# A change to a kernel

A Trainium2 kernel in raw Bass. Each change is traced through the code before it is run; then its result is given, and at the end why.

## The inputs

The reference program's inputs, by name, type and shape:

~~~text
x: float32 [4, 512, 256]
ctx_1024: float32 [4, 1601, 256]
mask_S2_ik0: int32 [1601]
L0_xattn_qkv_w: float32 [768, 256]
L0_xattn_proj_w: float32 [256, 256]
L0_xattn_proj_b: float32 [256]
L0_ffn_ln1_g: float32 [256]
L0_ffn_ln1_b: float32 [256]
L0_ffn_w_qkv: float32 [256, 768]
L0_ffn_b_qkv: float32 [768]
L0_ffn_w_o: float32 [256, 256]
L0_ffn_b_o: float32 [256]
L0_ffn_ln2_g: float32 [256]
L0_ffn_ln2_b: float32 [256]
L0_ffn_gate_w: float32 [256, 8]
L0_ffn_gate_b: float32 [8]
L0_ffn_W1: float32 [8, 256, 1024]
L0_ffn_b1: float32 [8, 1024]
L0_ffn_W2: float32 [8, 1024, 256]
L0_ffn_b2: float32 [8, 256]
~~~

## The kernel

This version passes the check below. Parts that the changes do not touch are left out, as marked.

~~~python
from contextlib import ExitStack
import numpy as np
import concourse.bass as bass
from concourse import mybir
P = 128
F32 = mybir.dt.float32
F32R = mybir.dt.float32r
I32 = mybir.dt.int32
U32 = mybir.dt.uint32
ALU = mybir.AluOpType
ACT = mybir.ActivationFunctionType
AX = mybir.AxisListType.X
PASSES = ((1, 0), (0, 1), (0, 0))
def xattn_moe_kernel(nc, x, ctx_in, mask, qkv_w, proj_w, proj_b, ln1_g, ln1_b, w_qkv, b_qkv, w_o, b_o,
                     ln2_g, ln2_b, gate_w, gate_b, W1, b1, W2, b2, out):
    B, S, D = x.shape
    M = ctx_in.shape[1]
    E, _, DFF = W1.shape
    DC = D // P
    NT = S // P
    MT = -(-M // P)
    ML = M - (MT - 1) * P
    MG = -(-M // 512)
    H = 16
    DK = D // H
    HG = H // 4
    FT = DFF // P
    NB = B * NT
    XSCALE = float(D // 8) ** -0.5
    SSCALE = float(DK) ** -0.5
    EPS = 1e-5
    def mrows(t):
        return P if t < MT - 1 else ML
    def mcols(g):
        return min(512, M - 512 * g)
    def bcast_rows(v, n):
        return v.rearrange("(a n) -> a n", a=1).to_broadcast([P, n])
    with ExitStack() as keep:
        def sb(name, shape, dt=F32, stack=keep):
            return stack.enter_context(nc.sbuf_tensor(name, shape, dt))
        PS = keep.enter_context(nc.psum_tensor("banks", [P, 8, 512], F32))
        def bank(i):
            return PS[:, i, :]
# ... lines 44 to 48 left out
        Wqkv_s = sb("w_qkv_s", [P, 2, DC, 3 * D], F32R)
# ... lines 50 to 58 left out
        bqk_col = sb("bqk_col", [P, 2 * DC])
        mask01 = sb("mask01", [P, MT])
        pile = sb("pile", [P, 2, 2, 4, P], F32R)
        ones_at = sb("ones_at", [P, 1])
        b1_col = sb("b1_col", [P, E * FT])
        tri = sb("before", [P, P])
# ... lines 65 to 67 left out
        x1_rows = nc.dram_tensor("x1_rows", (NB * P, D), F32).ap()
        x2_rows = nc.dram_tensor("x2_rows", (NB * P, D), F32).ap()
        BT = 2 * P
        BODY = 8
        NBLK = -(-(2 * NB * P // BT + E - 1) // BODY) * BODY
        sorted_in = nc.dram_tensor("sorted_in", ((NBLK + 2) * BT, D), F32).ap()
        sorted_out = nc.dram_tensor("sorted_out", (NBLK * BT, D), F32).ap()
        zeroed = keep.enter_context(nc.semaphore("zeroed"))
        ZR = (NBLK + 2) * BT // P
        ZC = ZR // 4
        def clear(sems):
            for s in sems:
                nc.sync.sem_clear(s)
            nc.all_engine_barrier()
        def semaphores(stack, names):
            made = {n: stack.enter_context(nc.semaphore(n)) for n in names.split()}
            return made, list(made.values())
        def chain(eng, sem):
            count = [0]
            def step(ins):
                count[0] += 1
                ins.then_inc(sem, 1)
                eng.wait_ge(sem, count[0])
            return step
        def product(pe, out_ap, lhsT, rhs, k_chunks, first=True, last=True):
            n = 0
            for k in range(k_chunks):
                for a, b in PASSES:
                    ins = pe.matmul(out_ap, lhsT(a, k), rhs(b, k), start=first and n == 0,
                                    stop=last and n == 3 * k_chunks - 1)
                    n += 1
            return ins
# ... lines 100 to 210 left out
        with ExitStack() as bs:
# ... lines 212 to 229 left out
            def inverse_root(pool, stats_ready, rstd_ready, n):
                pool.wait_ge(stats_ready, n)
                pool.tensor_tensor(rstd[:, :], veps[:, :], halves[:, 0:NT], ALU.pow).then_inc(rstd_ready, 1)
            with nc.Fori(0, B) as b:
                with ExitStack() as st:
# ... lines 235 to 256 left out
                    with nc.Block() as block:
                        @block.sync
                        def _(sp):
                            sp.dma_start(xq[:, :, :], xb.rearrange("(t p) d -> p t d", p=P)).then_inc(s["xq_in"], 16)
                            sp.dma_start(cn[:, 0:MT - 1, :], cb[0:(MT - 1) * P, :].rearrange("(t p) d -> p t d", p=P))\
                                .then_inc(s["ctx_in"], 16)
                            sp.dma_start(cn[0:ML, MT - 1, :], cb[(MT - 1) * P:M, :]).then_inc(s["ctx_in"], 16)
                            sp.dma_start(xr[:, :, :].rearrange("p (c r) d -> p c r d", r=2),
                                         xb.rearrange("(c p r) d -> p c r d", p=P, r=2)).then_inc(s["xr_in"], 16)
                            sp.wait_ge(s["xr_in"], 16)
                        @block.gpsimd
                        def _(pool):
                            inverse_root(pool, s["stats"], s["inv"], 1)
                            pool.wait_ge(s["ctx_in"], 32)
                            for t in range(MT):
                                m = mrows(t)
                                pool.tensor_scalar(cm[0:m, 0, t, :], cn[0:m, t, :], mask01[0:m, t:t + 1], None,
                                                   ALU.mult).then_inc(s["cm_hi"], 1)
                            pool.wait_ge(s["xr_in"], 16)
                            for t in range(NT):
                                pool.tensor_tensor(xr[:, t, :], xr[:, t, :], pb_row[:, :], ALU.add).then_inc(s["xr_ready"], 1)
                        @block.tensor
                        def _(pe):
# ... lines 280 to 301 left out
                            def scores(t):
                                if t:
                                    pe.wait_ge(s["p_ready"], t)
                                for g in range(MG):
                                    w = mcols(g) + mcols(g) % 2
                                    ins = product(pe, PS[:, g, 0:w], lambda a, k: qT[:, a, k, t * P:(t + 1) * P],
                                                  lambda a, k: cT[:, a, k, g * 512:g * 512 + w], DC)
                                ins.then_inc(s["s_ps"], 1)
                            def turn_probs(t):
                                pe.wait_ge(s["p_ready"], t + 1)
                                for g in range(MG):
                                    n = t * MG + g
                                    if n >= 2:
                                        pe.wait_ge(s["pT_lo"], n - 1)
                                    for i in range(4 * g, min(4 * g + 4, MT)):
                                        m = mrows(i)
                                        o = (i - 4 * g) * P
                                        ins = pe.transpose(PS[0:m, 4 + n % 2, o:o + P], pr[:, i * P:i * P + m],
                                                           ident[:, :])
                                    ins.then_inc(s["pT_ps"], 1)
# ... lines 322 to 348 left out
                            for r in range(2):
                                pe.wait_ge(s["t_lo"], r + 1)
                                for c in range(DC):
                                    product(pe, PS[:, 2 * r + c, 0:D],
                                            lambda a, k: WvT_s[:, a, k, c * P:(c + 1) * P],
                                            lambda a, k: tT[:, a, r, k * D:(k + 1) * D], DC).then_inc(s["y_ps"], 1)
                        @block.scalar
                        def _(act):
                            def round_off(src, dst, ready, n, done):
                                act.wait_ge(ready, n)
                                act.activation(dst, src, ACT.Copy).then_inc(done, 1)
                            for n, (g, c) in enumerate(groups):
                                w = mcols(g)
# ... lines 362 to 366 left out
                            def exp(t):
                                act.wait_ge(s["s_max"], t + 1)
                                if t:
                                    act.wait_ge(s["pT_ps"], MG * t)
                                act.activation(pr[:, :], PS[:, 0:MG, :].rearrange("p g n -> p (g n)")[:, 0:M],
                                               ACT.Exp, bias=nb[:, t:t + 1], scale=XSCALE,
                                               accum_out=rs[:, t:t + 1]).then_inc(s["p_ready"], 1)
                            exp(0)
                            for t in range(NT):
# ... lines 376 to 388 left out
                                act.activation(ac[:, 0, t, :], PS[:, 6 + t % 2, 0:D], ACT.Copy,
                                               scale=ri[:, t:t + 1]).then_inc(s["ac_hi"], 1)
                            for r in range(2):
                                round_off(bank(4 + r), tT[:, 0, r, :], s["t_ps"], r + 1, s["t_hi"])
                        @block.vector
                        def _(dve):
# ... lines 395 to 398 left out
                            dve.engine_nop().then_inc(s["xn_ready"], 1)
                            def remainder(src, hi, lo, ready, n, done):
                                dve.wait_ge(ready, n)
                                dve.tensor_tensor(lo, src, hi.bitcast(F32), ALU.subtract).then_inc(done, 1)
                            for n, (g, c) in enumerate(groups):
                                w = mcols(g)
# ... lines 405 to 411 left out
                            def row_max(t):
                                dve.wait_ge(s["s_ps"], t + 1)
                                own(dve.tensor_reduce(mx[:, t:t + 1],
                                                      PS[:, 0:MG, :].rearrange("p g n -> p (g n)")[:, 0:M], AX, ALU.max))
                                dve.tensor_scalar(nb[:, t:t + 1], mx[:, t:t + 1], -XSCALE, None, ALU.mult)\
                                    .then_inc(s["s_max"], 1)
                            row_max(0)
                            for t in range(MT):
# ... lines 420 to 425 left out
                            for t in range(NT):
                                for g in range(MG):
# ... lines 428 to 430 left out
                                    remainder(PS[0:m, 4 + n % 2, 0:k * P],
                                              pT[0:m, 0, 4 * g:4 * g + k, :].rearrange("p t n -> p (t n)"),
                                              pT[0:m, 1, 4 * g:4 * g + k, :].rearrange("p t n -> p (t n)"),
                                              s["pT_hi"], n + 1, s["pT_lo"])
                                dve.wait_ge(s["p_ready"], t + 1)
                                dve.reciprocal(ri[:, t:t + 1], rs[:, t:t + 1]).then_inc(s["ac_inv"], 1)
                                if t + 1 < NT:
                                    row_max(t + 1)
                                dve.wait_ge(s["ac_hi"], t + 1)
                                dve.scalar_tensor_tensor(out=ac[:, 1, t, :], in0=PS[:, 6 + t % 2, 0:D],
                                                         scalar=ri[:, t:t + 1], in1=ac[:, 0, t, :].bitcast(F32),
                                                         op0=ALU.mult, op1=ALU.subtract).then_inc(s["ac_lo"], 1)
                            for r in range(2):
                                remainder(bank(4 + r), tT[:, 0, r, :],
# ... lines 445 to 452 left out
                with ExitStack() as st:
# ... lines 454 to 463 left out
                    PG = 4
                    pe_ring = 6
                    pb = sb("s_probs", [P, pe_ring, 4, S], stack=st)
                    oT = sb("s_out_t", [P, HG, S], stack=st)
                    rec = sb("s_inv", [P, NT, H], stack=st)
                    on = sb("s_out", [P, NT, D], stack=st)
                    x2 = sb("x2", [P, NT, D], stack=st)
                    oS = hT
                    s, every = semaphores(st, "stats inv hn_ready own hT_ps h32_ready hT_hi hT_lo qk_ps qk_hi qk_lo v_ps v_ready "
                                              "pile_ps q_piled k_piled s_ps s_max m_ps m_hi m_lo m_rows st_ps p_ready pv_done o_ps "
                                              "oT_ready on_ps on_ready oS_ps oS_hi oS_lo x2_ps x2_ready h0_ready h0b stored")
                    LAG = 26
                    UNITS = H * NT
                    def s_unit(i):
                        return i // NT, i % NT
                    def t_unit(j):
                        return j // (4 * NT), (j // 4) % NT, j % 4
                    with nc.Block() as block:
                        @block.sync
                        def _(sp):
                            sp.dma_start(x1_rows[bass.ds(b * S, S), :].rearrange("(t p) d -> p t d", p=P), x1[:, :, :])\
                                .then_inc(s["stored"], 16)
                            for g in range(HG):
                                sp.wait_ge(s["m_lo"], g + 1)
                                for h in range(4):
                                    row = 64 * (h % 2) + 3 * DK
                                    sp.dma_start(Qs[row:row + 2, (4 * g + h) // 2, :].bitcast(F32),
                                                 m2[h:h + 1, g, :, :].bitcast(F32))\
                                        .then_inc(s["m_rows"], 16)
                            for t in range(NT):
                                sp.wait_ge(s["x2_ready"], t + 1)
# ... lines 495 to 497 left out
                        def _(pool):
                            inverse_root(pool, s["stats"], s["inv"], 1)
                            pool.memset(va[:, :, :, DK:32], 1.0)
                            inverse_root(pool, s["stats"], s["inv"], 2)
                            pool.wait_ge(s["h0_ready"], 1)
                            for t in range(NT):
                                pool.tensor_tensor(h0[:, t, :], h0[:, t, :], bo_row[:, :], ALU.add).then_inc(s["h0b"], 1)
                        @block.tensor
                        def _(pe):
                            def turn(src, b0, done):
                                for c in range(DC):
                                    for t in range(NT):
                                        ins = pe.transpose(PS[:, b0 + c, t * P:(t + 1) * P],
                                                           src[:, t, c * P:(c + 1) * P], ident[:, :])
                                    ins.then_inc(done, 1)
                            pe.wait_ge(s["hn_ready"], 1)
                            turn(hn, 0, s["hT_ps"])
                            pe.wait_ge(s["hT_lo"], DC)
                            for n in range(2 * DC):
                                product(pe, bank(2 + n), lambda a, k: Wqkv_s[:, a, k, n * P:(n + 1) * P],
                                        lambda a, k: hT[:, a, k, :], DC).then_inc(s["qk_ps"], 1)
                            for t in range(NT):
                                product(pe, PS[:, (6, 7, 0, 1)[t], 0:D], lambda a, k: hT[:, a, k, t * P:(t + 1) * P],
                                        lambda a, k: Wqkv_s[:, a, k, 2 * D:3 * D], DC).then_inc(s["v_ps"], 1)
                            pe.wait_ge(s["qk_lo"], 2 * DC)
                            for n in range(H):
                                at, q_or_k = n // 2, n % 2
                                if n >= 4:
                                    pe.wait_ge(s[("q_piled", "k_piled")[q_or_k]], at - 1)
                                for part in range(2):
                                    ins = pe.matmul(bank(2 + n % 4), pile[:, q_or_k, part, at % 4, :],
                                                    qk[:, part, q_or_k * DC + at // 4, :], start=part == 0, stop=part == 1)
                                ins.then_inc(s["pile_ps"], 1)
                            pe.wait_ge(s["v_ready"], NT)
                            pe.wait_ge(s["q_piled"], H // 2)
                            pe.wait_ge(s["k_piled"], H // 2)
                            def pv(u):
                                g, kt = u // NT, u % NT
                                pe.wait_ge(s["p_ready"], 4 * u + 4)
                                if kt == 0 and g:
                                    pe.wait_ge(s["oT_ready"], g)
                                for h in range(4):
                                    ins = pe.matmul(PS[32 * h:32 * h + 32, 6, :], va[:, kt, 4 * g + h, :],
                                                    pb[:, u % pe_ring, h, :], start=kt == 0, stop=kt == NT - 1)
                                ins.then_inc(s["pv_done"], 1)
                            for i in range(UNITS + LAG + 8):
                                if i < UNITS:
                                    h, qt = s_unit(i)
                                    r = 64 * (h % 2)
                                    if i >= 3:
                                        pe.wait_ge(s["s_max"], i - 2)
                                    pe.matmul(bank(i % 3), Qs[r:r + 3 * DK, h // 2, qt * P:(qt + 1) * P],
                                              Ks[r:r + 3 * DK, h // 2, :], start=True, stop=True).then_inc(s["s_ps"], 1)
                                if i % 16 == 2 and 1 <= i // 16 <= HG:
                                    g = i // 16 - 1
                                    pe.wait_ge(s["s_max"], 16 * (g + 1))
                                    if g:
                                        pe.wait_ge(s["m_lo"], g)
                                    for qt in range(NT):
                                        ins = pe.transpose(PS[0:4, 7, qt * P:(qt + 1) * P], mx[:, qt, 4 * g:4 * g + 4],
                                                           ident[:, :])
                                    ins.then_inc(s["m_ps"], 1)
                                j = i - LAG
                                if 0 <= j < UNITS:
                                    g, kt, hh = t_unit(j)
                                    h = 4 * g + hh
                                    r = 64 * (h % 2)
                                    if j % 16 == 0:
                                        pe.wait_ge(s["m_rows"], 64 * (g + 1))
                                    if j >= 3:
                                        pe.wait_ge(s["p_ready"], j - 2)
                                    pe.matmul(bank(3 + j % 3), Ks[r:r + 3 * DK + 2, h // 2, kt * P:(kt + 1) * P],
                                              Qs[r:r + 3 * DK + 2, h // 2, :], start=True, stop=True).then_inc(s["st_ps"], 1)
                                u = (j - 6) // 4
                                if j >= 6 and (j - 6) % 4 == 0 and u < UNITS // 4 and u % PG == PG - 1:
                                    for n in range(u - PG + 1, u + 1):
                                        pv(n)
                            pe.wait_ge(s["oT_ready"], HG)
                            for t in range(NT):
                                for g in range(HG):
# ... lines 578 to 582 left out
                            for t in range(NT):
                                product(pe, PS[:, t, 0:D], lambda a, k: oS[:, a, k, t * P:(t + 1) * P],
                                        lambda a, k: Wo_s[:, a, k, :], DC).then_inc(s["x2_ps"], 1)
                        @block.scalar
                        def _(act):
                            for c in range(DC):
                                act.wait_ge(s["hT_ps"], c + 1)
                                act.activation(h32[:, c, :], bank(c), ACT.Identity, bias=cols[:, 1, c:c + 1],
                                               scale=cols[:, 0, c:c + 1]).then_inc(s["h32_ready"], 1)
                                act.wait_ge(s["h32_ready"], c + 1)
                                act.activation(hT[:, 0, c, :], h32[:, c, :], ACT.Copy).then_inc(s["hT_hi"], 1)
                            for n in range(2 * DC):
                                act.wait_ge(s["qk_ps"], n + 1)
                                act.activation(qk[:, 0, n, :], bank(2 + n), ACT.Identity, bias=bqk_col[:, n:n + 1])\
                                    .then_inc(s["qk_hi"], 1)
                            for n in range(1, H, 2):
                                act.wait_ge(s["pile_ps"], n + 1)
                                act.activation(Ks[:, n // 2, :], bank(2 + n % 4), ACT.Identity, bias=ones_at[:, 0:1])\
                                    .then_inc(s["k_piled"], 1)
                            def keep_o(g):
                                act.wait_ge(s["pv_done"], NT * (g + 1))
                                act.activation(oT[:, g, :], bank(6), ACT.Copy).then_inc(s["oT_ready"], 1)
                            def round_max(g):
                                act.wait_ge(s["m_ps"], g + 1)
                                act.activation(m2[:, g, 0, :], PS[0:4, 7, :], ACT.Copy, scale=-1.0).then_inc(s["m_hi"], 1)
                            round_max(0)
                            for j in range(UNITS):
                                if j % 16 == 10 and j // 16 + 1 < HG:
                                    round_max(j // 16 + 1)
                                u = j // 4
                                if j % 4 == 0 and u >= pe_ring:
                                    act.wait_ge(s["pv_done"], u - pe_ring + 1)
                                act.wait_ge(s["st_ps"], j + 1)
                                act.activation(pb[:, u % pe_ring, j % 4, :], bank(3 + j % 3), ACT.Exp, scale=SSCALE)\
                                    .then_inc(s["p_ready"], 1)
                                if j % 16 == 4 and j > 16:
                                    keep_o(j // 16 - 1)
                            keep_o(HG - 1)
                            for c in range(DC):
                                act.wait_ge(s["oS_ps"], c + 1)
                                act.activation(oS[:, 0, c, :], bank(4 + c), ACT.Copy).then_inc(s["oS_hi"], 1)
                        @block.vector
                        def _(dve):
# ... lines 626 to 630 left out
                            def h_lo(n, c):
                                dve.wait_ge(s["hT_hi"], n)
                                dve.tensor_tensor(hT[:, 1, c, :], h32[:, c, :], hT[:, 0, c, :].bitcast(F32), ALU.subtract)\
                                    .then_inc(s["hT_lo"], 1)
                            for c in range(DC):
                                h_lo(c + 1, c)
                            for n in range(2 * DC):
                                dve.wait_ge(s["qk_hi"], n + 1)
                                dve.scalar_tensor_tensor(out=qk[:, 1, n, :], in0=bank(2 + n), scalar=bqk_col[:, n:n + 1],
                                                         in1=qk[:, 0, n, :].bitcast(F32), op0=ALU.add,
                                                         op1=ALU.subtract).then_inc(s["qk_lo"], 1)
                            for t in range(NT):
                                dve.wait_ge(s["v_ps"], t + 1)
                                dve.tensor_tensor(va[:, t, :, 0:DK],
                                                  PS[:, (6, 7, 0, 1)[t], 0:D].rearrange("p (h d) -> p h d", h=H),
                                                  bv_row[:, :].rearrange("p (h d) -> p h d", h=H), ALU.add)\
                                    .then_inc(s["v_ready"], 1)
                            for n in range(0, H, 2):
                                dve.wait_ge(s["pile_ps"], n + 1)
                                dve.tensor_copy(Qs[:, n // 2, :], bank(2 + n % 4)).then_inc(s["q_piled"], 1)
                            def max_lo(g):
                                dve.wait_ge(s["m_hi"], g + 1)
                                dve.scalar_tensor_tensor(out=m2[:, g, 1, :], in0=PS[0:4, 7, :], scalar=-1.0,
                                                         in1=m2[:, g, 0, :].bitcast(F32), op0=ALU.mult,
                                                         op1=ALU.subtract).then_inc(s["m_lo"], 1)
                            for i in range(UNITS):
                                h, qt = s_unit(i)
                                dve.wait_ge(s["s_ps"], i + 1)
                                dve.tensor_reduce(mx[:, qt, h:h + 1], bank(i % 3), AX, ALU.max).then_inc(s["s_max"], 1)
                                if i % 16 == 4 and i > 16:
                                    max_lo(i // 16 - 1)
                            max_lo(HG - 1)
                            for t in range(NT):
                                o = PS[:, t, :].rearrange("p (h d) -> p h d", d=32)
                                dve.wait_ge(s["on_ps"], t + 1)
                                own(dve.reciprocal(rec[:, t, :], o[:, :, DK]))
                                dve.tensor_tensor(on[:, t, :].rearrange("p (h d) -> p h d", h=H), o[:, :, 0:DK],
                                                  rec[:, t, :].unsqueeze(2).to_broadcast([P, H, DK]), ALU.mult)\
# ... lines 669 to 674 left out
                            for t in range(NT):
                                dve.wait_ge(s["x2_ps"], t + 1)
                                dve.tensor_tensor(x2[:, t, :], PS[:, t, 0:D], h0[:, t, :], ALU.add).then_inc(s["x2_ready"], 1)
                    clear(every)
        with ExitStack() as est:
# ... lines 680 to 683 left out
            TT = BT // P
            PIECE = DC * DFF // 4
            def expert_of(sp, j):
                return sp.value_load(block_expert[0:1, bass.ds(j, 1)], min_val=0, max_val=E - 1)
            def load_weights(sp, e, k, w_in):
                sp.dma_start(w1r[:, k % 2], W1[bass.ds(e, 1)].rearrange("a (c p) f -> p (a c) f", p=P)).then_inc(w_in, 16)
                sp.dma_start(w2r[:, k % 2], W2[bass.ds(e, 1)].rearrange("a (c p) d -> p (a c) d", p=P)).then_inc(w_in, 16)
                sp.dma_start(b1c[:, k % 4, :], b1_col[:, bass.ds(e * FT, FT)]).then_inc(w_in, 16)
            def piece(ap, i, n):
                size = DC * DFF // n
                return ap.rearrange("p c f -> p (c f)")[:, i * size:(i + 1) * size]
            def w1_piece(ap, i):
                return ap[:, i % DC, i // DC * (DFF // 2):(i // DC + 1) * (DFF // 2)]
            def w1_high(act, k, i, done):
                act.activation(w1_piece(w1s[:, k % 2, 0], i), w1_piece(w1r[:, k % 2], i), ACT.Copy).then_inc(done, 1)
            def w1_low(dve, k, i, ready, n, done):
                dve.wait_ge(ready, n)
                dve.tensor_tensor(w1_piece(w1s[:, k % 2, 1], i), w1_piece(w1r[:, k % 2], i),
                                  w1_piece(w1s[:, k % 2, 0], i).bitcast(F32), ALU.subtract).then_inc(done, 1)
            def w2_high(dve, k, i, done):
                dve.tensor_copy(piece(w2s[:, k % 2, 0], i, 2), piece(w2r[:, k % 2], i, 2)).then_inc(done, 1)
            def w2_low(pool, k, i, ready, n, done):
                pool.wait_ge(ready, n)
                pool.tensor_tensor(piece(w2s[:, k % 2, 1], i, 2), piece(w2r[:, k % 2], i, 2),
                                   piece(w2s[:, k % 2, 0], i, 2).bitcast(F32), ALU.subtract).then_inc(done, 1)
            with ExitStack() as st:
                x1a = sb("x1_all", [P, NB, D], stack=st)
# ... lines 711 to 739 left out
                loaded = [st.enter_context(nc.semaphore(f"rows_in_{b}")) for b in range(B)]
                def by_token(w):
                    return w.unsqueeze(2).to_broadcast([P, NB, E])
                def by_expert(w):
                    return w.unsqueeze(1).to_broadcast([P, NB, E])
                with nc.Block() as block:
                    @block.sync
                    def _(sp):
                        for b in range(B):
                            for dst, src in ((base, x2_rows), (x1a, x1_rows)):
                                sp.dma_start(dst[:, b * NT:(b + 1) * NT, :],
                                             src[b * S:(b + 1) * S, :].rearrange("(t p) d -> p t d", p=P))\
                                    .then_inc(loaded[b], 16)
# ... lines 753 to 775 left out
                    def _(pool):
# ... lines 777 to 782 left out
                        for t in range(NB):
                            for k in range(2):
                                pool.indirect_dma_start(
                                    out=sorted_in[:, :], out_offset=bass.IndirectOffsetOnAxis(ap=slot[:, k, t:t + 1], axis=0),
                                    in_=hx[:, t, :], in_offset=None).then_inc(s["scattered"], 16)
                        pool.wait_ge(s["scattered"], 32 * NB)
                    @block.tensor
                    def _(pe):
                        def turn(b):
                            pe.wait_ge(s["h_ready"], NT * (b + 1))
                            for c in range(DC):
                                n = b * DC + c
                                if n >= 4:
                                    pe.wait_ge(s["h32_ready"], n - 3)
                                for t in range(NT):
                                    ins = pe.transpose(PS[:, n % 4, t * P:(t + 1) * P],
                                                       hx[:, b * NT + t, c * P:(c + 1) * P], ident[:, :])
                                ins.then_inc(s["hT_ps"], 1)
# ... lines 801 to 907 left out
            with ExitStack() as st:
# ... lines 909 to 911 left out
                RING = 3
# ... lines 913 to 918 left out
                def turn(pe, k):
                    for c in range(DC):
                        for t in range(TT):
                            ins = pe.transpose(PS[:, 7, c * BT + t * P:c * BT + (t + 1) * P],
                                               xs[:, k % 2, t, c * P:(c + 1) * P], ident[:, :])
                    ins.then_inc(s["xT_ps"], 1)
                def x_high(act, k, c, n):
                    act.activation(x32[:, c, :], PS[:, 7, c * BT:(c + 1) * BT], ACT.Identity,
                                   bias=cols[:, 3, c:c + 1], scale=cols[:, 2, c:c + 1]).then_inc(s["x32_ready"], 1)
                    act.wait_ge(s["x32_ready"], n)
                    act.activation(xT[:, k % 2, 0, c, :], x32[:, c, :], ACT.Copy).then_inc(s["xT_hi"], 1)
                def x_low(dve, k, c, n):
                    dve.wait_ge(s["xT_hi"], n)
                    dve.tensor_tensor(xT[:, k % 2, 1, c, :], x32[:, c, :], xT[:, k % 2, 0, c, :].bitcast(F32),
                                      ALU.subtract).then_inc(s["xT_lo"], 1)
                def load_x(sp, j, buf):
                    sp.dma_start(xs[:, buf], sorted_in[bass.ds(j * BT, BT), :].rearrange("(t p) d -> p t d", p=P))\
                        .then_inc(s[f"x_in_{buf}"], 16)
                with nc.Block() as block:
                    @block.sync
                    def _(sp):
                        load_weights(sp, expert_of(sp, 0), 0, s["w_in_0"])
                        load_x(sp, 0, 0)
                        load_x(sp, 1, 1)
                        load_weights(sp, expert_of(sp, 1), 1, s["w_in_1"])
                        sp.wait_ge(s["w_in_1"], 48)
                        sp.wait_ge(s["x_in_1"], 16)
                    @block.tensor
                    def _(pe):
                        pe.wait_ge(s["x_in_0"], 16)
                        turn(pe, 0)
                    @block.scalar
                    def _(act):
                        act.wait_ge(s["w_in_0"], 48)
                        for i in range(4):
                            w1_high(act, 0, i, s["w1_hi"])
                        for c in range(DC):
                            act.wait_ge(s["xT_ps"], 1)
                            x_high(act, 0, c, c + 1)
                    @block.gpsimd
                    def _(pool):
                        for i in range(2):
                            w2_low(pool, 0, i, s["w2_hi"], i + 1, s["w2_lo"])
                    @block.vector
                    def _(dve):
                        dve.wait_ge(s["w_in_0"], 48)
                        for i in range(2):
                            w2_high(dve, 0, i, s["w2_hi"])
                        for i in range(4):
                            w1_low(dve, 0, i, s["w1_hi"], i + 1, s["w1_lo"])
                        for c in range(DC):
                            x_low(dve, 0, c, c + 1)
# ... lines 971 to 975 left out
                            def store(k):
                                sp.wait_ge(s["y_ready"], TT * (k + 1))
                                sp.dma_start(sorted_out[bass.ds((it * BODY + k) * BT, BT), :]
                                             .rearrange("(t p) d -> p t d", p=P), ys[:, k % 2]).then_inc(s[f"y_stored_{k % 2}"], 16)
# ... lines 980 to 996 left out
                        def _(pool):
                            for k in range(BODY):
                                for i in range(2):
                                    w2_low(pool, k + 1, i, s["w2_hi"], 2 * k + i + 1, s["w2_lo"])
                        @block.tensor
                        def _(pe):
                            def hidden(u):
                                k, f = u // FT, u % FT
                                if f == 0 and k:
                                    pe.wait_ge(s["xT_lo"], DC * k)
                                    pe.wait_ge(s["w1_lo"], 4 * k - 2)
                                if f == FT // 2 and k:
                                    pe.wait_ge(s["w1_lo"], 4 * k)
                                if u >= RING:
                                    pe.wait_ge(s["hid_ready"], u - RING + 1)
                                product(pe, PS[:, u % RING, 0:BT], lambda a, c: w1s[:, k % 2, a, c, f * P:(f + 1) * P],
                                        lambda a, c: xT[:, k % 2, a, c, :], DC).then_inc(s["hid_ps"], 1)
# ... lines 1014 to 1039 left out
                            def next_x(k, c):
                                act.wait_ge(s["xT_ps"], k)
                                if k >= 2:
                                    act.wait_ge(s["xT_lo"], DC * (k - 2) + c + 1)
                                    act.wait_ge(s["hid_ps"], (k - 1) * FT)
                                x_high(act, k, c, DC * (k - 1) + c + 1)
# ... lines 1046 to 1065 left out
                            def keep_y(k):
                                dve.wait_ge(s["used"], (k + 1) * FT)
                                if k >= 2:
                                    dve.wait_ge(s[f"y_stored_{k % 2}"], 16 * (k // 2))
                                for t in range(TT):
                                    dve.tensor_copy(ys[:, k % 2, t, :], PS[:, 3 + 2 * (k % 2) + t, 0:D])\
                                        .then_inc(s["y_ready"], 1)
# ... lines 1073 to 1092 left out
            with ExitStack() as st:
                yg = sb("expert_rows", [P, NB, 2, D], stack=st)
                s, every = semaphores(st, "own stored out_ready")
                got = [st.enter_context(nc.semaphore(f"picked_in_{t}")) for t in range(NB)]
# ... lines 1097 to 1099 left out
                    def _(sp):
                        for t in range(0, NB, 2):
                            sp.wait_ge(s["out_ready"], t + 2)
                            sp.dma_start(ov[:, t // 2], base[:, t:t + 2, :]).then_inc(s["stored"], 16)
                        sp.wait_ge(s["stored"], 16 * NB // 2)
                    @block.gpsimd
                    def _(pool):
                        for t in range(NB):
                            for k in range(2):
                                pool.indirect_dma_start(
                                    out=yg[:, t, k, :], out_offset=None, in_=sorted_out[:, :],
                                    in_offset=bass.IndirectOffsetOnAxis(ap=slot[:, k, t:t + 1], axis=0))\
                                    .then_inc(got[t], 16)
                    @block.vector
                    def _(dve):
                        own = chain(dve, s["own"])
                        for t in range(NB):
                            dve.wait_ge(got[t], 32)
                            own(dve.scalar_tensor_tensor(out=base[:, t, :], in0=yg[:, t, 0, :], scalar=gate[:, 0, t:t + 1],
                                                         in1=base[:, t, :], op0=ALU.mult, op1=ALU.add))
                            dve.scalar_tensor_tensor(out=base[:, t, :], in0=yg[:, t, 1, :], scalar=gate[:, 1, t:t + 1],
                                                     in1=base[:, t, :], op0=ALU.mult, op1=ALU.add).then_inc(s["out_ready"], 1)
_INS = ['x', 'ctx_1024', 'mask_S2_ik0', 'L0_xattn_qkv_w', 'L0_xattn_proj_w', 'L0_xattn_proj_b', 'L0_ffn_ln1_g',
        'L0_ffn_ln1_b', 'L0_ffn_w_qkv', 'L0_ffn_b_qkv', 'L0_ffn_w_o', 'L0_ffn_b_o', 'L0_ffn_ln2_g', 'L0_ffn_ln2_b',
        'L0_ffn_gate_w', 'L0_ffn_gate_b', 'L0_ffn_W1', 'L0_ffn_b1', 'L0_ffn_W2', 'L0_ffn_b2']
def kernel(**inputs):
# ... lines 1126 to 1131 left out
    for name in _INS:
        a = _np.ascontiguousarray(inputs[name])
        arrays[f"in_{name}_dram"] = a
        args.append(nc.dram_tensor(f"in_{name}_dram", a.shape, _mybir.dt.from_np(a.dtype), kind="ExternalInput").ap())
    args.append(nc.dram_tensor("out_0_dram", (4, 512, 256), _mybir.dt.float32, kind="ExternalOutput").ap())
# ... lines 1137 to 1140 left out
~~~

## The check

Each version is built for the chip and then run in the instruction-level simulator with its race detector on. The run must end, and the outputs must be finite and agree with the reference within bounds. A version can fail by a data race, a semaphore race, a deadlock, NaN or inf, wrong values, a read of memory that it has not written, or a refusal by the build. The simulator fills memory that was never written with NaN and refuses most reads of bytes that still belong to an earlier tile.

## Change 1, to the kernel above

~~~diff
--- before.py
+++ after.py
@@ -470,9 +470,9 @@
                     x2 = sb("x2", [P, NT, D], stack=st)
                     oS = hT
                     s, every = semaphores(st, "stats inv hn_ready own hT_ps h32_ready hT_hi hT_lo qk_ps qk_hi qk_lo v_ps v_ready "
-                                              "pile_ps q_piled k_piled s_ps s_max m_ps m_hi m_lo m_rows st_ps p_ready pv_done o_ps "
+                                              "pile_ps q_piled k_piled late_piled s_ps s_max m_ps m_lo m_rows st_ps p_ready pv_done o_ps "
                                               "oT_ready on_ps on_ready oS_ps oS_hi oS_lo x2_ps x2_ready h0_ready h0b stored")
-                    LAG = 26
+                    LAG = 24
                     UNITS = H * NT
                     def s_unit(i):
                         return i // NT, i % NT
@@ -510,27 +510,32 @@
                                         ins = pe.transpose(PS[:, b0 + c, t * P:(t + 1) * P],
                                                            src[:, t, c * P:(c + 1) * P], ident[:, :])
                                     ins.then_inc(done, 1)
+                            def project(n, b0):
+                                f = n % 2 * DC + n // 2
+                                product(pe, bank(b0), lambda a, k: Wqkv_s[:, a, k, f * P:(f + 1) * P],
+                                        lambda a, k: hT[:, a, k, :], DC).then_inc(s["qk_ps"], 1)
+                            def project_v(t):
+                                product(pe, PS[:, 5 + t // 2, t % 2 * D:(t % 2 + 1) * D],
+                                        lambda a, k: hT[:, a, k, t * P:(t + 1) * P],
+                                        lambda a, k: Wqkv_s[:, a, k, 2 * D:3 * D], DC).then_inc(s["v_ps"], 1)
+                            def pile_up(n, b0):
+                                at, q_or_k = n // 2, n % 2
+                                pe.wait_ge(s["qk_lo"], 2 * (at // 4) + 2)
+                                for part in range(2):
+                                    ins = pe.matmul(bank(b0), pile[:, q_or_k, part, at % 4, :],
+                                                    qk[:, part, q_or_k * DC + at // 4, :], start=part == 0, stop=part == 1)
+                                ins.then_inc(s["pile_ps"], 1)
                             pe.wait_ge(s["hn_ready"], 1)
                             turn(hn, 0, s["hT_ps"])
                             pe.wait_ge(s["hT_lo"], DC)
-                            for n in range(2 * DC):
-                                product(pe, bank(2 + n), lambda a, k: Wqkv_s[:, a, k, n * P:(n + 1) * P],
-                                        lambda a, k: hT[:, a, k, :], DC).then_inc(s["qk_ps"], 1)
-                            for t in range(NT):
-                                product(pe, PS[:, (6, 7, 0, 1)[t], 0:D], lambda a, k: hT[:, a, k, t * P:(t + 1) * P],
-                                        lambda a, k: Wqkv_s[:, a, k, 2 * D:3 * D], DC).then_inc(s["v_ps"], 1)
-                            pe.wait_ge(s["qk_lo"], 2 * DC)
-                            for n in range(H):
-                                at, q_or_k = n // 2, n % 2
+                            for n in range(2):
+                                project(n, 2 + n)
+                            for n in range(H // 2):
                                 if n >= 4:
-                                    pe.wait_ge(s[("q_piled", "k_piled")[q_or_k]], at - 1)
-                                for part in range(2):
-                                    ins = pe.matmul(bank(2 + n % 4), pile[:, q_or_k, part, at % 4, :],
-                                                    qk[:, part, q_or_k * DC + at // 4, :], start=part == 0, stop=part == 1)
-                                ins.then_inc(s["pile_ps"], 1)
-                            pe.wait_ge(s["v_ready"], NT)
-                            pe.wait_ge(s["q_piled"], H // 2)
-                            pe.wait_ge(s["k_piled"], H // 2)
+                                    pe.wait_ge(s[("q_piled", "k_piled")[n % 2]], n // 2 - 1)
+                                pile_up(n, 4 + n % 4)
+                            pe.wait_ge(s["q_piled"], H // 4)
+                            pe.wait_ge(s["k_piled"], H // 4)
                             def pv(u):
                                 g, kt = u // NT, u % NT
                                 pe.wait_ge(s["p_ready"], 4 * u + 4)
@@ -546,8 +551,19 @@
                                     r = 64 * (h % 2)
                                     if i >= 3:
                                         pe.wait_ge(s["s_max"], i - 2)
+                                    if i == UNITS // 2:
+                                        pe.wait_ge(s["late_piled"], H // 2)
                                     pe.matmul(bank(i % 3), Qs[r:r + 3 * DK, h // 2, qt * P:(qt + 1) * P],
                                               Ks[r:r + 3 * DK, h // 2, :], start=True, stop=True).then_inc(s["s_ps"], 1)
+                                if i in (0, 2):
+                                    project(2 + i // 2, 3 + i // 2)
+                                if i in (4, 5, 6, 7):
+                                    project_v(i - 4)
+                                if 8 <= i < 8 + H // 2:
+                                    n = i - 8
+                                    if n >= 2:
+                                        pe.wait_ge(s["late_piled"], n - 1)
+                                    pile_up(H // 2 + n, 3 + n % 2)
                                 if i % 16 == 2 and 1 <= i // 16 <= HG:
                                     g = i // 16 - 1
                                     pe.wait_ge(s["s_max"], 16 * (g + 1))
@@ -562,6 +578,9 @@
                                     g, kt, hh = t_unit(j)
                                     h = 4 * g + hh
                                     r = 64 * (h % 2)
+                                    if j == 0:
+                                        pe.wait_ge(s["late_piled"], H // 2)
+                                        pe.wait_ge(s["v_ready"], NT)
                                     if j % 16 == 0:
                                         pe.wait_ge(s["m_rows"], 64 * (g + 1))
                                     if j >= 3:
@@ -591,24 +610,30 @@
                                                scale=cols[:, 0, c:c + 1]).then_inc(s["h32_ready"], 1)
                                 act.wait_ge(s["h32_ready"], c + 1)
                                 act.activation(hT[:, 0, c, :], h32[:, c, :], ACT.Copy).then_inc(s["hT_hi"], 1)
-                            for n in range(2 * DC):
+                            def round_qk(n, b0):
                                 act.wait_ge(s["qk_ps"], n + 1)
-                                act.activation(qk[:, 0, n, :], bank(2 + n), ACT.Identity, bias=bqk_col[:, n:n + 1])\
+                                f = n % 2 * DC + n // 2
+                                act.activation(qk[:, 0, f, :], bank(b0), ACT.Identity, bias=bqk_col[:, f:f + 1])\
                                     .then_inc(s["qk_hi"], 1)
-                            for n in range(1, H, 2):
+                            def keep_stack(n, b0, done):
                                 act.wait_ge(s["pile_ps"], n + 1)
-                                act.activation(Ks[:, n // 2, :], bank(2 + n % 4), ACT.Identity, bias=ones_at[:, 0:1])\
-                                    .then_inc(s["k_piled"], 1)
+                                if n % 2:
+                                    ins = act.activation(Ks[:, n // 2, :], bank(b0), ACT.Identity, bias=ones_at[:, 0:1])
+                                else:
+                                    ins = act.activation(Qs[:, n // 2, :], bank(b0), ACT.Copy)
+                                ins.then_inc(done, 1)
+                            for n in range(2):
+                                round_qk(n, 2 + n)
+                            for n in range(1, H // 2, 2):
+                                keep_stack(n, 4 + n % 4, s["k_piled"])
+                            for n in range(2, 4):
+                                round_qk(n, 1 + n)
+                            for n in range(H // 2):
+                                keep_stack(H // 2 + n, 3 + n % 2, s["late_piled"])
                             def keep_o(g):
                                 act.wait_ge(s["pv_done"], NT * (g + 1))
                                 act.activation(oT[:, g, :], bank(6), ACT.Copy).then_inc(s["oT_ready"], 1)
-                            def round_max(g):
-                                act.wait_ge(s["m_ps"], g + 1)
-                                act.activation(m2[:, g, 0, :], PS[0:4, 7, :], ACT.Copy, scale=-1.0).then_inc(s["m_hi"], 1)
-                            round_max(0)
                             for j in range(UNITS):
-                                if j % 16 == 10 and j // 16 + 1 < HG:
-                                    round_max(j // 16 + 1)
                                 u = j // 4
                                 if j % 4 == 0 and u >= pe_ring:
                                     act.wait_ge(s["pv_done"], u - pe_ring + 1)
@@ -634,32 +659,40 @@
                                     .then_inc(s["hT_lo"], 1)
                             for c in range(DC):
                                 h_lo(c + 1, c)
-                            for n in range(2 * DC):
+                            def qk_low(n, b0):
+                                f = n % 2 * DC + n // 2
                                 dve.wait_ge(s["qk_hi"], n + 1)
-                                dve.scalar_tensor_tensor(out=qk[:, 1, n, :], in0=bank(2 + n), scalar=bqk_col[:, n:n + 1],
-                                                         in1=qk[:, 0, n, :].bitcast(F32), op0=ALU.add,
+                                dve.scalar_tensor_tensor(out=qk[:, 1, f, :], in0=bank(b0), scalar=bqk_col[:, f:f + 1],
+                                                         in1=qk[:, 0, f, :].bitcast(F32), op0=ALU.add,
                                                          op1=ALU.subtract).then_inc(s["qk_lo"], 1)
-                            for t in range(NT):
-                                dve.wait_ge(s["v_ps"], t + 1)
+                            def keep_v(t):
+                                dve.wait_ge(s["v_ps"], t // 2 * 2 + 2)
                                 dve.tensor_tensor(va[:, t, :, 0:DK],
-                                                  PS[:, (6, 7, 0, 1)[t], 0:D].rearrange("p (h d) -> p h d", h=H),
+                                                  PS[:, 5 + t // 2, t % 2 * D:(t % 2 + 1) * D].rearrange("p (h d) -> p h d", h=H),
                                                   bv_row[:, :].rearrange("p (h d) -> p h d", h=H), ALU.add)\
                                     .then_inc(s["v_ready"], 1)
-                            for n in range(0, H, 2):
-                                dve.wait_ge(s["pile_ps"], n + 1)
-                                dve.tensor_copy(Qs[:, n // 2, :], bank(2 + n % 4)).then_inc(s["q_piled"], 1)
-                            def max_lo(g):
-                                dve.wait_ge(s["m_hi"], g + 1)
+                            def round_max(g):
+                                dve.wait_ge(s["m_ps"], g + 1)
+                                own(dve.tensor_scalar(m2[:, g, 0, :], PS[0:4, 7, :], -1.0, None, ALU.mult))
                                 dve.scalar_tensor_tensor(out=m2[:, g, 1, :], in0=PS[0:4, 7, :], scalar=-1.0,
                                                          in1=m2[:, g, 0, :].bitcast(F32), op0=ALU.mult,
                                                          op1=ALU.subtract).then_inc(s["m_lo"], 1)
+                            for n in range(2):
+                                qk_low(n, 2 + n)
+                            for n in range(0, H // 2, 2):
+                                dve.wait_ge(s["pile_ps"], n + 1)
+                                dve.tensor_copy(Qs[:, n // 2, :], bank(4 + n % 4)).then_inc(s["q_piled"], 1)
                             for i in range(UNITS):
                                 h, qt = s_unit(i)
                                 dve.wait_ge(s["s_ps"], i + 1)
                                 dve.tensor_reduce(mx[:, qt, h:h + 1], bank(i % 3), AX, ALU.max).then_inc(s["s_max"], 1)
-                                if i % 16 == 4 and i > 16:
-                                    max_lo(i // 16 - 1)
-                            max_lo(HG - 1)
+                                if i in (1, 3):
+                                    qk_low(2 + i // 2, 3 + i // 2)
+                                if i in (6, 7, 8, 9):
+                                    keep_v(i - 6)
+                                if i % 16 == 3 and i > 16:
+                                    round_max(i // 16 - 1)
+                            round_max(HG - 1)
                             for t in range(NT):
                                 o = PS[:, t, :].rearrange("p (h d) -> p h d", d=32)
                                 dve.wait_ge(s["on_ps"], t + 1)
~~~

### Trace

1. Hunks in order, with D=256, DC=2, NT=4, H=16, DK=16, HG=4, UNITS=64.
 - Names: `m_hi` leaves, `late_piled` enters, `LAG` goes from 26 to 24.
 - PE helpers: `project(n, b0)`, `project_v(t)` (banks 5 and 6, two halves each), `pile_up(n, b0)`. The prologue projects only n=0,1 (banks 2,3) and piles n=0..7 (banks 4..7).
 - PE loop: projections 2,3 at i=0,2 (banks 3,4); v at i=4..7; piles 8..15 at i=8..15 (banks 3,4); a wait at i=32.
 - PE at j=0: waits on `late_piled` and `v_ready`.
 - ACT: `round_qk`, `keep_stack`; `round_max` removed.
 - DVE: `qk_low`, `keep_v`, `round_max` spread through the score loop.

2. Index mapping. `f = n % 2 * DC + n // 2` gives n=0→0, 1→2, 2→1, 3→3, so q and k of chunk 0 come first. `pile_up` reads `qk[:, part, q_or_k * DC + at // 4, :]`: at=0..3 needs f=0 and 2, at=4..7 needs f=1 and 3. Its wait is `2 * (at // 4) + 2`, that is 2, then 4. DVE raises `qk_lo` in the order n=0,1,2,3, so 2 means f=0,2 and 4 means all. ACT and DVE use the same f for the `qk` slice and bias. The mapping is consistent.

3. Prologue banks. Is bank 0..3 free at the start? `turn(hn, 0, ...)` fills banks 0 and 1; `hT_lo` at DC follows `hT_hi`, which follows ACT's `h32_ready`, so ACT has read both banks before a score lands there. `project(0)`, `project(1)` go to banks 2 and 3; ACT reads `round_qk(n, 2 + n)`, then DVE `qk_low(n, 2 + n)` after `qk_hi`, so the two readers never share a bank at one time.
 Piles n=0..3 take banks 4..7. n=4 waits `q_piled`≥1 (n=0 out of bank 4), n=5 `k_piled`≥1 (n=1 out of bank 5), n=6 and 7 wait for 2. ACT's list `range(1, 8, 2)` and DVE's `range(0, 8, 2)` use `4 + n % 4`. Then both counts reach H//4=4, so banks 4..7 are drained before the loop.

4. First loop trips on PE. i=0: score into bank 0, then `project(2, 3)`; bank 3 was released by `qk_lo`≥2. i=2: score into bank 2 (also released by `qk_lo`≥2), then `project(3, 4)`; bank 4's last pile, n=4, was copied under `q_piled`≥4. ACT: `round_qk(n, 1 + n)` gives banks 3 and 4. DVE: i=1 gives `qk_low(2, 3)`, i=3 gives `qk_low(3, 4)`. All agree.

5. v projections. i=4,5 write halves of bank 5, i=6,7 halves of bank 6. Does the second group's `start=True` spoil the first half? The Trainium skill's PSUM page says first_mm clears bits over the bank and not data; the first group has ended, so nothing more is added to it. Does DVE read bank 5 while PE still writes its other half? `keep_v` waits `t // 2 * 2 + 2`, so t=0,1 wait for 2 and t=2,3 for 4. While DVE reads bank 5 PE writes bank 6. No collision.

6. Late piles. i=8: n=0, pile 8 into bank 3; `qk_lo`≥4 shows projections 2 and 3 read out of banks 3 and 4. i=10: n=2 waits `late_piled`≥1, pile 8 out of bank 3. i=15: n=7 waits 6, so n=5 left bank 4. ACT runs `keep_stack(H // 2 + n, 3 + n % 2, ...)` in that order after `pile_ps`≥9+n. `late_piled` has one incrementing engine, and it ends at 8.

7. Are Qs/Ks read before they are written? Scores i<32 use h//2 of 0..3, covered by the prologue waits. i=32 is h=8, index 4, and waits `late_piled`≥8. ST units start at j=0, i=24, after the same wait. The sync DMA writes rows 48,49 (and 112,113) of Qs index 4..7 only at g=2,3, after `m_lo`≥3, which follows maxima of scores beyond 32, hence after `late_piled`≥8. ACT's full-column copies cannot overwrite or race those rows.

8. Cycle search between PE and DVE. DVE i=1 blocks on `qk_hi`≥3, from ACT, from `project(2)` at i=0: issued. DVE i=3 needs `project(3)` at i=2: issued. DVE i=6 needs `v_ps`≥2, from i=4,5, whose scores wait `s_max`≥2 and 3: already met. DVE i=8 needs `v_ps`≥4, from i=7, needing `s_max`≥5: met. PE i=8 needs `qk_lo`≥4, done after DVE trip 3, whose score was issued at i=3. ACT goes round_qk 0,1, odd stacks, round_qk 2,3, stacks 8..15, the order in which PE produces them. No cycle.

9. Maxima. PE transposes at i=18, 34, 50, 66 for g=0..3, waiting `s_max`≥16(g+1) and `m_lo`≥g. DVE runs `round_max` after trips 19, 35, 51 and after the loop. For g=0, trip 19 needs score 19, and PE at i=19 needs `s_max`≥17: met. Bank 7 last held pile 7, drained under `k_piled`≥4. g=1 waits `m_lo`≥1, which follows both DVE reads of bank 7. The new `tensor_scalar` writes `m2` and the next instruction reads it on DVE; the skill's Vector page says same-engine order does not make that safe, but `own(...)` waits on completion. `own` is set up on lines left out of the excerpt, and is used later in the same function. Operands are one PSUM input, SBUF output, 4-byte, partitions 0..3. Multiplying by -1 into the F32R tile gives the high part as the ACT copy did, and the remainder is taken from what was stored.

10. Shorter lag. j=0 at i=24 needs `m_rows`≥64, from `m_lo`=1 at DVE trip 19, with scores through 24 already issued. j=16 at i=40 needs `m_lo`=2 (trip 35); j=32 at i=56 needs trip 51; j=48 at i=72 needs the final one, fed at i=66. Can a later group's DMAs meet the 64? Group 1's are issued after `m_ps`=2, from PE i=34, behind the wait at i=24. Likewise 128 is awaited at i=40 before i=50, and 192 at i=56 before i=66. No semaphore race.

11. ST and pv banks. j=0,1 take banks 3,4 (`late_piled`≥8), j=2 bank 5 and pv bank 6 (`v_ready`≥4). The last pv group is j=66, i=90, inside `range(96)`. First pv group is j=18; ACT at j=20 waits `pv_done`≥4, and at j=24 `pv_done`≥1: met. `pv(3)` needs `p_ready`≥16, which ACT reaches before j=18.

12. Lifetimes. `project_v` now reads hT until i=7; `oS = hT` is written only after `oS_ps`, long after on PE. The removed `m_hi` has no printed user left. ACT Copy from PSUM to Qs replaces the DVE copy legally. Whether unprinted lines 454-463 make qk share bytes with another tile is not visible, and no printed line suggests it.

13. Weighing: no fault found. The riskiest new access is late piles into banks 3/4 and their stack copies into Qs/Ks overlapping live scores; `pe.wait_ge(s["late_piled"], H // 2)` at j=0 and i=32, with the per-bank `n - 1` wait, closes it. The forecast is that the version passes.

Verdict before the run: it passes the check (chance of passing: 90 in 100).

### Result

The version passed the check.

## Why change 1 passed

A near version failed with a data race:

~~~text
PsumBankConflict: PSUM bank conflict (core 0): DVE READ(banks) and the earlier PE WRITE(banks) both use PSUM bank 5, partitions 0-31, and nothing orders them: the earlier instruction is PE instruction #477 and engine DVE is only synchronized with PE instructions through #471.
Prior Instruction I-1167 :  PE Matmult out=[dt.float32@banks_set+2816:[[4096, 128], [1, 256]]] in=[dt.float32r@w_qkv_s_set+1280:[[3072, 128], [1, 256]], dt.float32r@h_ts_set+640:[[2048, 128], [1, 128]]] start_tensor_calc=False stop_tensor_calc=True tile_size=(128, 128) tile_position=(0, 0)  update:S[v_ps]++1
[cut]
~~~

From that version to this one:

~~~diff
--- before.py
+++ after.py
@@ -667,5 +667,5 @@
                                                          op1=ALU.subtract).then_inc(s["qk_lo"], 1)
                             def keep_v(t):
-                                dve.wait_ge(s["v_ps"], t + 1)
+                                dve.wait_ge(s["v_ps"], t // 2 * 2 + 2)
                                 dve.tensor_tensor(va[:, t, :, 0:DK],
                                                   PS[:, 5 + t // 2, t % 2 * D:(t % 2 + 1) * D].rearrange("p (h d) -> p h d", h=H),
@@ -689,6 +689,6 @@
                                 if i in (1, 3):
                                     qk_low(2 + i // 2, 3 + i // 2)
-                                if i in (5, 6, 7, 8):
-                                    keep_v(i - 5)
+                                if i in (6, 7, 8, 9):
+                                    keep_v(i - 6)
                                 if i % 16 == 3 and i > 16:
                                     round_max(i // 16 - 1)
~~~

The easiest place to break is bank sharing by the v projections. `project_v(t)` writes `PS[:, 5 + t // 2, t % 2 * D:(t % 2 + 1) * D]`, so t=0 and t=1 fill two halves of bank 5, and t=2 and t=3 two halves of bank 6. DVE reads those halves in `keep_v`. The PSUM page of the Trainium skill states the rule: two engines on one bank and quadrant at once collide, even at disjoint columns.

The line that holds it is `dve.wait_ge(s["v_ps"], t // 2 * 2 + 2)`: 2 for t=0,1 and 4 for t=2,3, so both halves are written before either is read. The trips `i in (6, 7, 8, 9)` go with it: `keep_v(0)` needs the product that PE issues at i=5.

The near version waited `t + 1`. After `v_ps` reached 1, DVE could read the first half of bank 5 while PE wrote the second. The message says so: a DVE READ and a PE WRITE, both on bank 5, PE instruction #477 against a synchronization through #471. Six matmuls make one product (DC=2 times three passes), so DVE was exactly one `project_v` behind. The printed output offset, 2816 = 5·512 + 256, is the second half of bank 5.

The trace in hindsight. The forecast was right. Step 5 decided it: it asked whether DVE reads bank 5 while PE still writes its other half, and closed that on `t // 2 * 2 + 2`, the line whose older form raced. Step 13 ranked the late piles in banks 3 and 4 as riskiest; the near version's run broke at bank 5 instead. Step 8 is right in "i=7, needing `s_max`≥5: met": PE at i=7 waits `i - 2` = 5, which is met, so the number stands and the step holds. Step 9 leaned on left-out lines for `own`, and step 12 for what shares qk's bytes; the pass settles both for the simulator, not for the chip.

To carry over. When two matmul results are packed into halves of one PSUM bank and nothing holds the second write back until the first half has been read, check that the reader on another engine waits for the last write to the bank, not for its own half, and that its place in the loop is not ahead of anything that this write's issue waits for.
